# A change to a kernel

A Trainium2 kernel in raw Bass. Each change is traced through the code before it is run; then its result is given, and at the end why.

## The inputs

From the reference program:

~~~python
kernel_name = 'mk_audio_tower_d1_tok_aud1d768_r4_af593a'
~~~

The reference program's inputs, by name, type and shape:

~~~text
x: float32 [4, 120000]
L0_tok_cw0: float32 [128, 1, 10]
L0_tok_cb0: float32 [128]
L0_tok_gw0: float32 [128]
L0_tok_gb0: float32 [128]
L0_tok_cw1: float32 [128, 128, 3]
L0_tok_cb1: float32 [128]
L0_tok_gw1: float32 [128]
L0_tok_gb1: float32 [128]
L0_tok_cw2: float32 [128, 128, 3]
L0_tok_cb2: float32 [128]
L0_tok_gw2: float32 [128]
L0_tok_gb2: float32 [128]
L0_tok_cw3: float32 [128, 128, 3]
L0_tok_cb3: float32 [128]
L0_tok_gw3: float32 [128]
L0_tok_gb3: float32 [128]
L0_tok_cw4: float32 [128, 128, 3]
L0_tok_cb4: float32 [128]
L0_tok_gw4: float32 [128]
L0_tok_gb4: float32 [128]
L0_tok_cw5: float32 [128, 128, 2]
L0_tok_cb5: float32 [128]
L0_tok_gw5: float32 [128]
L0_tok_gb5: float32 [128]
L0_tok_pw: float32 [192, 128]
L0_tok_pb: float32 [192]
L0_attn_W_Q: float32 [12, 192, 64]
L0_attn_b_Q: float32 [12, 64]
L0_attn_W_K: float32 [12, 192, 64]
L0_attn_b_K: float32 [12, 64]
L0_attn_W_V: float32 [12, 192, 64]
L0_attn_b_V: float32 [12, 64]
L0_attn_W_O: float32 [12, 64, 192]
L0_attn_b_O: float32 [192]
L0_ffn_gate_w: float32 [192, 8]
L0_ffn_gate_b: float32 [8]
L0_ffn_w1: float32 [8, 192, 768]
L0_ffn_b1: float32 [8, 768]
L0_ffn_w2: float32 [8, 768, 192]
L0_ffn_b2: float32 [8, 192]
~~~

## The kernel

This version passes the check below. Parts that the changes do not touch are left out, as marked.

~~~python
from contextlib import ExitStack
import numpy as np
import concourse.bass as bass
from concourse import mybir
BATCH, SAMPLES = 4, 120000
COLS, PITCH = 125, 126
ROWS = [192, 96, 48, 24, 12, 6]
CONV_LAYERS, CH, GROUP = 6, 128, 4
TAPS0, STRIDE0 = 10, 5
PER_COL = SAMPLES // COLS
SUB, NBLK = 6, 32
WIN = STRIDE0 * (SUB - 1) + TAPS0
WSCALE = 64.0
BLK_STEP = SUB * STRIDE0
D, HEADS, DH, EXPERTS, FF = 192, 12, 64, 8, 768
D1 = D - 128
PAIRS = HEADS // 2
TOK = ROWS[5] * COLS
SEQ = TOK - 1
TT = -(-TOK // 128)
LASTM = TOK - 128 * (TT - 1)
TILES = BATCH * TT
SLOT_TILES = (BATCH * SEQ + EXPERTS * 127) // 128
ROW = 2 * D + 1
NO_TOKEN = 1 << 20
EPS = 1e-5
SCALE = DH ** -0.5
MASKED = -8.0e5
ACT_ENGINE, DVE_ENGINE = "act", "dve"
def tile_rows(i):
    return LASTM if i == TT - 1 else 128
def tower_jobs():
    jobs = []
    t = 0
    for j in range(8):
        jobs += [("conv0", (j, i), (ACT_ENGINE,)) for i in range(3)]
        while t < ROWS[1] // 8 and min(16 * t + 16, ROWS[0] - 1) // 24 <= j - 1:
            jobs.append(("conv", (1, 8 * t, (4, 4)), (ACT_ENGINE,)))
            t += 1
    while t < ROWS[1] // 8:
        jobs.append(("conv", (1, 8 * t, (4, 4)), (ACT_ENGINE,)))
        t += 1
    jobs.append(("group", (1,), (DVE_ENGINE,)))
    for layer in range(2, CONV_LAYERS):
        r = 0
        while r < ROWS[layer]:
            cut = (3, 3) if layer == 5 else (4, 4) if ROWS[layer] - r >= 8 else (4,)
            jobs.append(("conv", (layer, r, cut), (ACT_ENGINE,)))
            r += sum(cut)
        jobs.append(("group", (layer,), (DVE_ENGINE,)))
    jobs += [("embed", (0,), (DVE_ENGINE,)), ("embed", (1,), (DVE_ENGINE,))]
    jobs += [("xtr", (0,), (DVE_ENGINE,)), ("xtr", (1,), (ACT_ENGINE,)), ("xtr", (2,), (DVE_ENGINE,))]
    jobs += [("q", (), (ACT_ENGINE,)), ("k", (), (ACT_ENGINE,)), ("v", (), (ACT_ENGINE,))]
    jobs += [("s", (k,), (ACT_ENGINE,)) for k in range(2)]
    return jobs
PROBS = 3
Z_AT = TT * 128
STEPS = 2 * TT
def pair_jobs(last):
    jobs = []
    for k in range(STEPS):
        ahead = k + 2
        if ahead < STEPS:
            jobs.append(("s", (ahead,), (ACT_ENGINE,)))
        elif ahead == STEPS + 1 and not last:
            jobs.append(("s", (STEPS,), (ACT_ENGINE,)))
        if k in (TT - 1, TT) and not last:
            jobs.append(("q" if k == TT - 1 else "k", (), (ACT_ENGINE,)))
        jobs.append(("pt", (k,), (DVE_ENGINE, ACT_ENGINE) if k % TT >= 4 else (DVE_ENGINE,)))
        if k:
            jobs.append(("z", (k - 1,), (ACT_ENGINE,)))
    if not last:
        jobs.append(("s", (STEPS + 1,), (ACT_ENGINE,)))
    jobs.append(("z", (STEPS - 1,), (ACT_ENGINE,)))
    if not last:
        jobs.append(("v", (), (ACT_ENGINE,)))
    jobs.append(("zt", (), (DVE_ENGINE,)))
    return jobs
def samples_jobs():
    return [("xt", (0,), (DVE_ENGINE,)), ("xt", (1,), (DVE_ENGINE,)), ("gram", (), (DVE_ENGINE,)),
            ("taps", (), (DVE_ENGINE,)), ("chan", (), (DVE_ENGINE,)), ("group", (0,), (DVE_ENGINE,))]
def post_jobs():
    jobs = [("wo", (0,), (DVE_ENGINE,)), ("wo", (1,), (DVE_ENGINE,))]
    xt0, xt1, gram, taps, chan, group = samples_jobs()
    jobs += [xt0, xt1, gram, ("tr", (0,), (DVE_ENGINE,)), ("tr", (1,), (ACT_ENGINE,)), taps,
             ("gate", (), (DVE_ENGINE,)), chan, group]
    return jobs
def setup_jobs():
    jobs = [("cwt", (l,), (DVE_ENGINE,)) for l in range(1, CONV_LAYERS)]
    jobs += [("cw0t", (), (ACT_ENGINE,)), ("pwt", (), (ACT_ENGINE,))] + samples_jobs()
    return jobs + [("pad", (), (ACT_ENGINE,))] * (-len(jobs) % 4)
SETUP, TOWER, PAIR, LAST_PAIR, POST, MOE = range(6)
JOBS = {SETUP: setup_jobs(), TOWER: tower_jobs(), PAIR: pair_jobs(False), LAST_PAIR: pair_jobs(True),
        POST: post_jobs()}
def ring_length(phase):
    return sum(job[0] != "z" for job in JOBS[phase])
while (ring_length(TOWER) + ring_length(LAST_PAIR) + ring_length(POST)) % 4:
    JOBS[POST].append(("pad", (), (DVE_ENGINE,)))
assert ring_length(SETUP) % 4 == 0 and ring_length(PAIR) % 4 == 0
PHASES = (SETUP, TOWER, PAIR, LAST_PAIR, POST)
def ring_positions(phase):
    positions, r, of_pt = [], 0, {}
    for kind, args, _ in JOBS[phase]:
        if kind == "z":
            positions.append(of_pt[args])
            continue
        if kind == "pt":
            of_pt[args] = r
        positions.append(r)
        r += 1
    return positions
RING = {f: ring_positions(f) for f in PHASES}
RING0 = {SETUP: 0, TOWER: 0, PAIR: ring_length(TOWER), LAST_PAIR: ring_length(TOWER),
         POST: ring_length(TOWER) + ring_length(LAST_PAIR)}
def slot_of(phase, n):
    return RING0[phase] + RING[phase][n]
def readers(phase, engine):
    return sum(engine in job[2] for job in JOBS[phase])
NORM_CHUNKS = {1: [9] + [8] * 10 + [7], 2: [9] + [8] * 4 + [7], 3: [9, 8, 7], 4: [9, 3], 5: [6]}
SPLITS = [(0, d) for d in range(24)] + [(l, c) for l in range(1, 5) for c in range(len(NORM_CHUNKS[l]))]
STAGES = 4
def low_engine(layer, piece):
    if layer == 0:
        return DVE_ENGINE if piece % 3 == 2 else "pool"
    return "pool" if piece % 2 else DVE_ENGINE
COUNTS = {
    "ps_full": tuple(len(JOBS[f]) for f in PHASES),
    "act_freed": tuple(readers(f, ACT_ENGINE) for f in PHASES),
    "dve_freed": tuple(readers(f, DVE_ENGINE) for f in PHASES),
    "x_loaded": (32, 32, 0, 0, 0),
    "var_ready": (1, CONV_LAYERS, 0, 0, 2),
    "rstd_ready": (1, CONV_LAYERS, 0, 0, 2),
    "x_split": (2, 0, 0, 0, 1),
    "channel_stats": (1, CONV_LAYERS - 1, 0, 0, 1),
    "affine_ready": (1, CONV_LAYERS - 1, 0, 0, 1),
    "norm_done": (0, sum(len(c) for c in NORM_CHUNKS.values()), 0, 0, 0),
    "hi_done": (0, len(SPLITS), 0, 0, 0),
    "lo_dve": (0, sum(low_engine(*u) == DVE_ENGINE for u in SPLITS), 0, 0, 0),
# ... lines 139 to 149 left out
    "head1_stacked": (0, 64, 64, 0, 0),
    "smax_done": (0, 2, STEPS, STEPS - 2, 0),
    "rinv_ready": (0, 0, STEPS, STEPS, 0),
    "h1_ready": (0, 0, 0, 0, 1),
    "scratch_stored": (16, 0, 0, 0, 64),
    "dve_step": (14, 35, STEPS, STEPS - 2, 16),
}
def lows(engine, unit):
    return sum(low_engine(*u) == engine for u in SPLITS[:SPLITS.index(unit) + 1])
def split_unit_of(layer, row):
    if layer == 0:
        return (0, 3 * (row // 24) + 2)
    return (layer, next(c for c in range(len(NORM_CHUNKS[layer])) if row < sum(NORM_CHUNKS[layer][:c + 1])))
def at(sem, phase, k, b=None, pr=None):
    setup, *each = COUNTS[sem]
    tower, pair, last_pair, post = each
    before_last = tower + (PAIRS - 1) * pair
# ... lines 167 to 175 left out
def act_order(phase):
    order, held = [], None
    for n, (kind, args, who) in enumerate(JOBS[phase]):
        if ACT_ENGINE not in who:
            continue
        if kind == "s" and phase in (PAIR, LAST_PAIR):
            if held is not None:
                order.append(held)
            held = n
            continue
        order.append(n)
        if kind == "z" and held is not None:
            order.append(held)
            held = None
    assert held is None
    return order
ACT_ORDER = {f: act_order(f) for f in PHASES}
def freed(phase, engine, n):
    if engine == ACT_ENGINE and phase in (PAIR, LAST_PAIR):
        return ACT_ORDER[phase].index(n) + 1
    return sum(engine in job[2] for job in JOBS[phase][:n + 1])
def norm_chunk_of(layer, row):
    before = sum(len(NORM_CHUNKS[i]) for i in range(1, layer))
    edge = 0
    for n, rows in enumerate(NORM_CHUNKS[layer]):
        edge += rows
        if row < edge:
            return before + n + 1
def job_index(phase, kind, args):
    return next(n for n, job in enumerate(JOBS[phase]) if job[0] == kind and job[1] == args)
def exp_done(phase, k):
    if k < 2 and phase != TOWER:
        return k - 1
    return freed(phase, ACT_ENGINE, job_index(phase, "s", (k,)))
def transposed_before(phase, k):
    if k < 0:
        return job_index(PAIR, "pt", (k + STEPS,)) + 1 - len(JOBS[PAIR])
    return job_index(phase, "pt", (k,)) + 1
def audio_tower(nc, ins, out):
    fp32, fp16, bf16, i32 = mybir.dt.float32, mybir.dt.float16, mybir.dt.bfloat16, mybir.dt.int32
    ALU, ACT, AX = mybir.AluOpType, mybir.ActivationFunctionType, mybir.AxisListType
    h1_dram = nc.dram_tensor("h1_scratch", (TILES, 128, D), fp32, kind="Internal").ap()
    x2_dram = nc.dram_tensor("x2_scratch", (TILES, 128, D), fp32, kind="Internal").ap()
    slot_dram = nc.dram_tensor("slot_scratch", (SLOT_TILES * 128, ROW), fp32, kind="Internal").ap()
    ctx = ExitStack()
    with ctx:
        def sb(name, shape, dt=fp32):
            return ctx.enter_context(nc.sbuf_tensor(name, shape, dt))
        def sem(name):
            return ctx.enter_context(nc.semaphore(name))
# ... lines 226 to 267 left out
        neg_half = sb("neg_half", [128, TT])
        smax = sb("smax", [128, STEPS])
        nmax = sb("nmax", [128, STEPS])
        rsum = sb("rsum", [128, STEPS])
        rinv = sb("rinv", [128, STEPS])
        logits = sb("logits", [128, TT, EXPERTS])
        pick = sb("pick", [128, TT, EXPERTS])
# ... lines 275 to 278 left out
        xt = sb("xt", [3 * WIN, NBLK, PITCH], fp16)
        H0, Y1 = (ROWS[0] + 1) * PITCH, (ROWS[1] + 1) * PITCH
        STAGE = 8 * PITCH
        ARENA = H0 + Y1 + STAGES * STAGE
        arena = sb("arena", [128, ARENA])
        stage = arena[:, H0 + Y1:ARENA].rearrange("p (s n) -> p s n", s=STAGES)
        def rows_at(first, layer):
            return arena[:, first:first + (ROWS[layer] + 1) * PITCH]
        Y2, Y3, Y4, Y5 = Y1, H0 + 49 * PITCH, 30 * PITCH, H0 + 80 * PITCH
        ys = [None, rows_at(H0, 1), rows_at(Y2, 2), rows_at(Y3, 3), rows_at(Y4, 4), rows_at(Y5, 5)]
        hs = []
        for l, first in enumerate((0, 0, H0, 0, H0)):
            both = rows_at(first, l).bitcast(fp16)
            n = (ROWS[l] + 1) * PITCH
            hs.append((both[:, 0:n], both[:, n:2 * n]))
        cursor = [0]
        def take(n):
            a = arena[:, cursor[0]:cursor[0] + n]
            cursor[0] += n
            return a
# ... lines 299 to 329 left out
        before = take(128)
# ... lines 331 to 351 left out
        for _ in range(2):
            xtile.append(take(D))
            rest.append(take(D + 1))
            xe0.append(take(128))
            xe1.append(take(128))
            hid.append(take(FF))
            hidt.append(take(FF).rearrange("p (c t) -> p c t", c=FF // 128))
            out_tile.append(take(D))
        assert cursor[0] <= ARENA - EXPERTS * (FF + PAIRS * D + D), cursor[0]
        ps = ctx.enter_context(nc.psum_tensor("ps", [128, 8 * 512], fp32))
        def slot(n):
            return ps[:, (n % 4) * 1024:(n % 4 + 1) * 1024]
        def bank(n, i):
            return ps[:, (n % 4) * 1024 + 512 * i:(n % 4) * 1024 + 512 * i + 512]
        S = {name: sem(name) for name in COUNTS}
# ... lines 367 to 383 left out
        N_CONSTS = 15
        N_MOE_CONSTS = 12
        block = ctx.enter_context(nc.Block())
        def wait(eng, name, phase, k, b=None, pr=None):
            assert at(name, phase, k, 0, 0) > 0, (name, phase, k)
            eng.wait_ge(S[name], at(name, phase, k, b, pr))
        def first_layer_rows(a, piece):
            j, i = piece // 3, piece % 3
            rows = a[:, 24 * j * PITCH:24 * (j + 1) * PITCH].rearrange("p (k m c) -> p m k c", m=SUB, c=PITCH)
            return rows[:, 2 * i:2 * i + 2, :, :]
        def split_views(layer, piece):
            if layer == 0:
                src = stage[:, piece % STAGES, :].rearrange("p (m k c) -> p m k c", m=2, c=PITCH)
                return src, first_layer_rows(hs[0][0], piece), first_layer_rows(hs[0][1], piece)
            r = sum(NORM_CHUNKS[layer][:piece])
            cut = slice(r * PITCH, (r + NORM_CHUNKS[layer][piece]) * PITCH)
            return ys[layer][:, cut], hs[layer][0][:, cut], hs[layer][1][:, cut]
        n_weight_dmas = 0
        @block.sync
        def _(sp):
            nonlocal n_weight_dmas
            def load(dst, src):
                nonlocal n_weight_dmas
                sp.dma_start(dst, src, allow_slow_non_contiguous=True).then_inc(weights_loaded, 16)
                n_weight_dmas += 1
            def col(a):
                return a.rearrange("(p a) -> p a", a=1)
# ... lines 411 to 424 left out
            for n, name in enumerate("QKV"):
                for hh in range(2):
                    load(bqkv[DH * hh:DH * hh + DH, n, :],
                         ins[f"L0_attn_b_{name}"].rearrange("(a h) m -> h m a", h=2)[hh, :, :])
            def load_pair(pr):
                for n, name in enumerate("QKV"):
                    w = ins[f"L0_attn_W_{name}"].rearrange("(a h) d m -> a d h m", h=2)
                    for buf, rows in ((wqkv0, (0, 128)), (wqkv1[0:D1], (128, D)), (wqkv1[D1:128], (128, D))):
                        if isinstance(pr, int):
                            src = w[pr, rows[0]:rows[1], :, :]
                        else:
                            src = w[bass.ds(pr, 1), rows[0]:rows[1], :, :].rearrange("a d h m -> (a d) h m")
                        sp.dma_start(buf[:, n, :].rearrange("p (h m) -> p h m", h=2), src
                                     ).then_inc(S["w_loaded"], 16)
            def stack_heads(phase, b, pr=None):
                wait(sp, "parts_ready", phase, 1, b, pr)
                for hh in range(2):
                    if hh == 1 and phase == PAIR:
                        wait(sp, "ps_full", phase, job_index(phase, "s", (STEPS - 1,)) + 1, b, pr)
                    rows = slice(DH * hh, DH * hh + DH)
                    for part in range(2):
                        half = slice(DH * part, DH * part + DH)
                        sp.dma_start(q_stack[half, hh, :], q_parts[rows, part, :]
                                     ).then_inc(S[f"head{hh}_stacked"], 16)
                        sp.dma_start(k_stack[half, hh, :, :], k_parts[rows, :, :]
                                     ).then_inc(S[f"head{hh}_stacked"], 16)
            load_pair(0)
            sp.wait_ge(S["w_split"], 1)
# ... lines 453 to 457 left out
            def store_tokens(b):
                wait(sp, "h1_ready", POST, 1, b)
                for src, dst in ((h, h1_dram), (xn, x2_dram)):
                    full = dst[bass.ds(b * TT, TT - 1), :, :].rearrange("t p d -> p t d")
                    sp.dma_start(full, src[:, 0:TT - 1, :]).then_inc(S["scratch_stored"], 16)
                    last = dst[bass.ds(b * TT + TT - 1, 1), 0:LASTM, :].rearrange("t p d -> p t d")
                    sp.dma_start(last, src[0:LASTM, TT - 1:TT, :]).then_inc(S["scratch_stored"], 16)
# ... lines 465 to 478 left out
            def load_experts(some):
                for e in some:
                    sp.dma_start(w1b[0:D1, e, :], ins["L0_ffn_w1"][e, 128:D, :]).then_inc(experts_loaded, 16)
                    sp.dma_start(w2[:, e, :, :], ins["L0_ffn_w2"][e, :, :].rearrange("(c p) d -> p c d", p=128)
                                 ).then_inc(experts_loaded, 16)
# ... lines 484 to 509 left out
            def load_x(i, par, first=False):
                j = i * 2 + par
                if not first:
                    sp.wait_ge(xt_full, j - 1)
                sp.dma_start(xtile[par], slot_dram[bass.ds(j * 128, 128), 0:D]).then_inc(xtile_loaded[par], 16)
            def load_rest(i, par, first=False):
                j = i * 2 + par
                if not first:
                    sp.wait_ge(out_scattered[par], i * 16)
                    sp.wait_ge(scatter_begun[par], i)
                sp.dma_start(rest[par], slot_dram[bass.ds(j * 128, 128), D:ROW]).then_inc(rest_loaded[par], 16)
# ... lines 521 to 541 left out
            def const(ins_, wait_last=True):
                steps[0] += 1
                ins_.then_inc(consts_ready, 1)
                if wait_last:
                    pool.wait_ge(consts_ready, steps[0])
# ... lines 547 to 566 left out
            def load_samples(b):
                x = ins["x"][b:b + 1, :] if isinstance(b, int) else ins["x"][bass.ds(b, 1), :]
                rows = x.rearrange("a (p n) -> (a p) n", n=PER_COL)
                pool.dma_start(xa[0:COLS, 0:PER_COL], rows).then_inc(S["x_loaded"], 16)
                pool.dma_start(xa[0:COLS - 1, PER_COL:PER_COL + STRIDE0], rows[1:COLS, 0:STRIDE0]
                               ).then_inc(S["x_loaded"], 16)
# ... lines 573 to 585 left out
            def group_rstd(phase, k, b=None):
                wait(pool, "var_ready", phase, k, b)
                g.tensor_tensor(tmp[:, 2:3], tmp[:, 1:2], neg_half[:, 0:1], ALU.pow).then_inc(S["rstd_ready"], 1)
            def split_next(b, pr):
                wait(pool, "head1_stacked", PAIR, 0, b, pr)
                once = ones_col[:, :].to_broadcast([128, TOK])
                for kind, full, parts in (("q", q_full, q_parts), ("k", k_full, k_parts)):
                    wait(pool, "act_freed", PAIR, freed(PAIR, ACT_ENGINE, job_index(PAIR, kind, ())), b, pr)
                    g.tensor_tensor(parts[:, 0, :], full, once, ALU.mult).then_inc(S[f"{kind}_high"], 1)
                    wait(pool, f"{kind}_high", PAIR, 1, b, pr)
                    last = g.tensor_tensor(parts[:, 1, :], full, parts[:, 0, :], ALU.subtract)
                last.then_inc(S["parts_ready"], 1)
# ... lines 598 to 602 left out
                def low_parts(layer):
                    for unit in SPLITS:
                        if unit[0] == layer and low_engine(*unit) == "pool":
                            wait(pool, "hi_done", TOWER, SPLITS.index(unit) + 1, b)
                            src, high, low = split_views(*unit)
                            g.tensor_tensor(low, src, high, ALU.subtract).then_inc(S["lo_pool"], 1)
# ... lines 609 to 628 left out
            def moe_const(ins_):
                steps[0] += 1
                ins_.then_inc(moe_consts, 1)
                pool.wait_ge(moe_consts, steps[0])
# ... lines 633 to 657 left out
            def scatter_out(i, par):
                j = i * 2 + par
                pool.wait_ge(rest_loaded[par], i * 16 + 16)
                pool.wait_ge(y_taken, j + 1)
                g.tensor_tensor(carry[:, par:par + 1], ones_col[:, :], ones_col[:, :], ALU.mult
                                ).then_inc(scatter_begun[par], 1)
                pool.indirect_dma_start(out=out.rearrange("b s d -> (b s) d"),
                                        out_offset=bass.IndirectOffsetOnAxis(
                                            ap=rest[par][:, D:D + 1].bitcast(mybir.dt.uint32), axis=0),
                                        in_=out_tile[par], in_offset=None, bounds_check=BATCH * SEQ - 1,
                                        oob_is_err=False).then_inc(out_scattered[par], 16)
# ... lines 669 to 673 left out
        def _(act):
            a = nc.scalar
            def jobs_of(phase):
                for n in ACT_ORDER[phase]:
                    kind, args, who = JOBS[phase][n]
                    yield slot_of(phase, n), n, kind, args
# ... lines 680 to 687 left out
                else:
                    a.activation(spare[:, n + 10:n + 11], bank(g, 0)[:, 0:1], ACT.Copy).then_inc(S["act_freed"], 1)
            def normalise(layer, b):
                wait(act, "affine_ready", TOWER, layer, b)
                r = 0
                for rows in NORM_CHUNKS[layer]:
                    src = ys[layer][:, r * PITCH:(r + rows) * PITCH]
                    dst = src
                    if layer == 5:
                        src = src.rearrange("p (r c) -> p r c", c=PITCH)[:, :, 0:COLS]
                        dst = h5t.rearrange("p (c r) -> p r c", r=rows)
                    a.activation(dst, src, ACT.Gelu_apprx_tanh, bias=affine[:, 1:2], scale=affine[:, 0:1]
                                 ).then_inc(S["norm_done"], 1)
                    r += rows
            def attention_job(phase, g, n, kind, args, b, pr=None):
                if kind == "s":
                    (k,) = args
                    i, k_ = k % TT, k % STEPS
                    m = tile_rows(i)
                    if phase != TOWER:
                        wait(act, "ps_full", phase, transposed_before(phase, k - PROBS), b, pr)
                    wait(act, "smax_done", phase, k + 1 if phase == TOWER else k - 1, b, pr)
                    a.activation(prob[k % PROBS][0:m, 0:128 * i + m], slot(g)[0:m, 0:128 * i + m], ACT.Exp,
                                 bias=nmax[0:m, k_:k_ + 1], scale=SCALE, accum_out=rsum[0:m, k_:k_ + 1]
                                 ).then_inc(S["act_freed"], 1)
                    return
                wait(act, "ps_full", phase, n + 1, b, pr)
                if kind in ("q", "k"):
                    if phase == PAIR:
                        wait(act, "parts_ready", phase, 0, b, pr)
                    dst, w = (q_parts, 0) if kind == "q" else (k_parts, 1)
                    src = slot(g).rearrange("p (k n) -> p k n", k=2)[:, :, 0:TOK // 2]
                    bias = bqkv[:, w, 0:1] if phase == TOWER else bqkv[:, w, bass.ds(pr + 1, 1)]
                    full = q_full if kind == "q" else k_full
                    if phase == TOWER:
                        a.activation(dst[:, 0, :].rearrange("p (k n) -> p k n", k=2), src, ACT.Identity, bias=bias,
                                     scale=1.0 / WSCALE)
                    a.activation(full.rearrange("p (k n) -> p k n", k=2), src, ACT.Identity, bias=bias,
                                 scale=1.0 / WSCALE).then_inc(S["act_freed"], 1)
                elif kind == "v":
                    src = slot(g).rearrange("p (t c) -> p t c", c=128)
                    a.activation(vt[:, 0:TT, :], src[:, 0:TT, :], ACT.Copy, scale=1.0 / WSCALE
                                 ).then_inc(S["act_freed"], 1)
                elif kind == "pt":
                    (k,) = args
                    i = k % TT
                    m = tile_rows(i)
                    src = slot(g).rearrange("p (t c) -> p t c", c=128)
                    if i == 4:
                        a.activation(probt[k % 2][:, 4, 0:m], src[:, 4, 0:m], ACT.Copy
                                     ).then_inc(S["act_freed"], 1)
                    else:
                        a.activation(probt[k % 2][:, 4:6, 0:m], src[:, 4:6, 0:m], ACT.Copy
                                     ).then_inc(S["act_freed"], 1)
                else:
                    assert kind == "z"
                    (k,) = args
                    i, hh = k % TT, k // TT
                    m = tile_rows(i)
                    wait(act, "rinv_ready", phase, k + 1, b, pr)
                    a.activation(z[0:m, i, DH * hh:DH * hh + DH], slot(g)[0:m, Z_AT:Z_AT + DH], ACT.Copy,
                                 scale=rinv[0:m, k:k + 1]).then_inc(S["act_freed"], 1)
            with act.Fori(0, BATCH) as b:
                layer = 0
                for g, n, kind, args in jobs_of(TOWER):
                    if kind == "conv":
                        if args[0] > 1 and args[1] == 0:
                            normalise(args[0] - 1, b)
                        layer, r, cut = args
                        wait(act, "ps_full", TOWER, n + 1, b)
                        rows = cut[0]
                        dst = ys[layer][:, r * PITCH:(r + sum(cut)) * PITCH]
                        src = slot(g).rearrange("p (k n) -> p k n", k=2)[:, 0:len(cut), 0:rows * PITCH]
                        a.activation(dst.rearrange("p (k n) -> p k n", k=len(cut)), src, ACT.Identity,
                                     scale=1.0 / WSCALE).then_inc(S["act_freed"], 1)
                    elif kind == "conv0":
# ... lines 764 to 798 left out
            def take_hidden(j, par):
                act.wait_ge(hid_full, j + 1)
                src = slot(1 + par).rearrange("p (k n) -> p k n", k=2)[:, :, 0:FF // 2]
                a.activation(hid[par].rearrange("p (k n) -> p k n", k=2), src, ACT.Gelu).then_inc(hid_taken, 1)
            def take_hidt_end(j, par):
                act.wait_ge(hidt_full, j + 1)
                a.activation(hidt[par][:, 4:6, :], bank(1 + par, 1)[:, 0:256].rearrange("p (c t) -> p c t", c=2),
                             ACT.Copy).then_inc(hidt_taken_act, 1)
# ... lines 807 to 814 left out
        def _(dve):
            v = nc.vector
            state = {"phase": SETUP, "n": 0, "b": None, "pr": None}
            def enter(phase, b=None, pr=None):
                state.update(phase=phase, n=0, b=b, pr=pr)
            def step(ins_):
                state["n"] += 1
                ins_.then_inc(S["dve_step"], 1)
                dve.wait_ge(S["dve_step"], at("dve_step", state["phase"], state["n"], state["b"], state["pr"]))
            def carry_wait():
                v.memset(spare[:, 3:4], 0.0)
            def leave():
                index = PHASES.index(state["phase"])
                assert state["n"] == COUNTS["dve_step"][index], (index, state["n"])
            v.memset(xa[:, :], 0.0).then_inc(S["x_split"], 1)
            v.memset(cw0pad, 0.0).then_inc(pads_ready, 1)
# ... lines 831 to 859 left out
            def group_stats(layer, pieces, b):
                step(last_bn[0])
                carry_wait()
                step(v.bn_aggr(mv[:, :], bn[:, 0:pieces, :].rearrange("p n s -> p (n s)")))
                step(v.tensor_tensor(ms[:, 0:1], mv[:, 0:1], channel_par[:, 0, layer:layer + 1], ALU.add))
                v.scalar_tensor_tensor(out=ms[:, 1:2], in0=ms[:, 0:1], scalar=ms[:, 0:1], in1=mv[:, 1:2],
                                       op0=ALU.mult, op1=ALU.add).then_inc(S["channel_stats"], 1)
# ... lines 867 to 911 left out
            def take_token_rows(g, part, in1, last_inc=True):
                if part == 0:
                    for k in range(2):
                        last = v.tensor_tensor(h[:, 2 * k:2 * k + 2, :],
                                               bank(g, k)[:, 0:2 * D].rearrange("p (t d) -> p t d", t=2),
                                               in1(2 * k, 2, 128), ALU.add)
                else:
                    v.tensor_tensor(h[:, 4, :], bank(g, 0)[:, 0:D], in1(4, 1, 128), ALU.add)
                    last = v.tensor_tensor(h[0:LASTM, 5, :], bank(g, 0)[0:LASTM, D:2 * D], in1(5, 1, LASTM),
                                           ALU.add)
                last.then_inc(S["dve_freed"], 1)
            def halo(layer, b):
                r = ROWS[layer] * PITCH
                high, low = hs[layer]
                v.tensor_copy(high[:, r:r + PITCH], high[:, 1:1 + PITCH])
                v.tensor_copy(low[:, r:r + PITCH], low[:, 1:1 + PITCH]).then_inc(S["halo_done"], 1)
            def split(unit, b):
                src, high, low = split_views(*unit)
                n = SPLITS.index(unit) + 1
                v.tensor_copy(high, src).then_inc(S["hi_done"], 1)
                if low_engine(*unit) == DVE_ENGINE:
                    dve.wait_ge(S["hi_done"], at("hi_done", TOWER, n, b))
                    v.tensor_tensor(low, src, high, ALU.subtract).then_inc(S["lo_dve"], 1)
            def wait_split(unit, b):
                wait(dve, "hi_done", TOWER, SPLITS.index(unit) + 1, b)
                for engine, name in ((DVE_ENGINE, "lo_dve"), ("pool", "lo_pool")):
                    if lows(engine, unit):
                        wait(dve, name, TOWER, lows(engine, unit), b)
            def attention_job(phase, n, kind, args, b, pr=None):
                g = slot_of(phase, n)
                wait(dve, "ps_full", phase, n + 1, b, pr)
                if kind in ("q", "k"):
                    wait(dve, "act_freed", phase, freed(phase, ACT_ENGINE, n), b, pr)
                    full, dst = (q_full, q_parts) if kind == "q" else (k_full, k_parts)
                    last = v.tensor_tensor(dst[:, 1, :], full, dst[:, 0, :], ALU.subtract)
                    if kind == "k":
                        last.then_inc(S["parts_ready"], 1)
                elif kind == "s":
                    (k,) = args
                    i, k_ = k % TT, k % STEPS
                    m = tile_rows(i)
                    step(v.reduce_max(smax[0:m, k_:k_ + 1], slot(g)[0:m, 0:128 * i + m], AX.X))
                    v.tensor_scalar(nmax[0:m, k_:k_ + 1], smax[0:m, k_:k_ + 1], -SCALE, None, ALU.mult
                                    ).then_inc(S["smax_done"], 1)
                elif kind == "pt":
                    (k,) = args
                    i = k % TT
                    m = tile_rows(i)
                    src = slot(g).rearrange("p (t c) -> p t c", c=128)
                    w = min(i + 1, 4)
                    v.tensor_copy(probt[k % 2][:, 0:w, 0:m], src[:, 0:w, 0:m]).then_inc(S["dve_freed"], 1)
                    wait(dve, "act_freed", phase, exp_done(phase, k), b, pr)
                    v.reciprocal(rinv[0:m, k:k + 1], rsum[0:m, k:k + 1]).then_inc(S["rinv_ready"], 1)
                else:
                    assert kind == "zt"
                    a = PAIRS - 1 if pr is None else pr
                    dst = zt[:, a, 0:TOK] if pr is None else zt[:, bass.ds(a, 1), 0:TOK].rearrange("p a t -> p (a t)")
                    bias = bqkv[:, 2, a:a + 1] if pr is None else bqkv[:, 2, bass.ds(a, 1)]
                    v.tensor_scalar(dst, slot(g)[:, 0:TOK], bias, None, ALU.add).then_inc(S["dve_freed"], 1)
            last_bn = [None]
            def split_samples(phase, b=None):
                wait(dve, "x_loaded", phase, 32 if phase == SETUP else 0, b)
                main = xa[:, 0:PER_COL].rearrange("p (n k) -> p n k", k=BLK_STEP)
                tail = xa[:, BLK_STEP:BLK_STEP + PER_COL].rearrange("p (n k) -> p n k", k=BLK_STEP)[:, :, 0:WIN - BLK_STEP]
                v.tensor_copy(xstack[:, :, 0:BLK_STEP], main)
                step(v.tensor_copy(xstack[:, :, BLK_STEP:WIN], tail))
                v.tensor_tensor(xstack[:, :, WIN:WIN + BLK_STEP], main, xstack[:, :, 0:BLK_STEP], ALU.subtract)
                v.tensor_tensor(xstack[:, :, WIN + BLK_STEP:2 * WIN], tail, xstack[:, :, BLK_STEP:WIN], ALU.subtract)
                v.tensor_copy(xstack[:, :, 2 * WIN:3 * WIN], xstack[:, :, 0:WIN]).then_inc(S["x_split"], 1)
            def samples_job(phase, n, b=None):
# ... lines 982 to 995 left out
                elif kind == "chan":
                    wait(dve, "ps_full", phase, n + 1, b)
                    count = float(COLS * ROWS[0] - 1)
                    bias = channel_par[:, 0, 0:1]
                    v.tensor_scalar(ms[:, 0:1], bank(g, 0)[:, TAPS0:TAPS0 + 1], 1.0 / count, bias, ALU.mult,
# ... lines 1001 to 1019 left out
            with dve.Fori(0, BATCH) as b:
                enter(TOWER, b)
                pieces = 0
                for n, (kind, args, who) in enumerate(JOBS[TOWER]):
# ... lines 1024 to 1027 left out
                    elif kind == "group":
# ... lines 1029 to 1032 left out
                        if 1 <= layer <= 4:
                            r = 0
                            for c, rows in enumerate(NORM_CHUNKS[layer]):
                                wait(dve, "norm_done", TOWER, norm_chunk_of(layer, r), b)
                                split((layer, c), b)
                                r += rows
                            if layer < 4:
                                wait_split((layer, 0), b)
                                halo(layer, b)
                    elif kind == "conv":
                        layer, r, cut = args
                        if layer == 1 and r == 0:
                            wait_split((0, 0), b)
                            halo(0, b)
                        wait(dve, "act_freed", TOWER, freed(TOWER, ACT_ENGINE, n), b)
                        rows = ys[layer].rearrange("p (r c) -> p r c", c=PITCH)
                        for c in cut:
                            if r + c == ROWS[layer]:
                                v.bn_stats(bn[:, pieces, :], rows[:, r:r + c - 1, 0:COLS])
                                last_bn[0] = v.bn_stats(bn[:, pieces + 1, :], rows[:, r + c - 1, 0:COLS - 1])
# ... lines 1053 to 1127 left out
            def chain(ins_):
                total[0] += 1
                ins_.then_inc(S["dve_step"], 1)
                dve.wait_ge(S["dve_step"], at("dve_step", MOE, total[0]))
# ... lines 1132 to 1157 left out
            def take_xt(j, par):
                dve.wait_ge(xt_full, j + 1)
                v.tensor_copy(xe0[par], bank(0, par)[:, 0:128])
                v.tensor_copy(xe1[par][0:D1, :], bank(0, par)[0:D1, 128:256]).then_inc(xt_taken, 1)
            def take_hidt(j, par):
                dve.wait_ge(hidt_full, j + 1)
                v.tensor_copy(hidt[par][:, 0:4, :], bank(1 + par, 0).rearrange("p (c t) -> p c t", c=4)
                              ).then_inc(hidt_taken_dve, 1)
            def take_y(i, par, first=False):
                j = i * 2 + par
                dve.wait_ge(y_full, j + 1)
                dve.wait_ge(rest_loaded[par], i * 16 + 16)
                if not first:
                    dve.wait_ge(out_scattered[par], i * 16)
                v.tensor_tensor(out_tile[par], bank(3, par)[:, 0:D], rest[par][:, 0:D], ALU.add
                                ).then_inc(y_taken, 1)
            def two_tiles(i, first=False, last=False):
                j = i * 2
                take_hidt(j, 0)
                take_xt(j + 2, 0)
                if not last:
                    take_xt(j + 3, 1)
                take_hidt(j + 1, 1)
                take_y(i, 0, first)
                take_y(i, 1, first)
# ... lines 1183 to 1191 left out
        def _(pe):
# ... lines 1193 to 1214 left out
            def carry_wait(g):
                t.transpose(bank(g, 0)[:, 384:512], ident[:, :], ident[:, :])
# ... lines 1217 to 1219 left out
                def before(n):
                    kinds = ["xt", "gram", "taps", "chan", "group"]
                    return job_index(phase, kinds[kinds.index(kind) - 1], ())
# ... lines 1223 to 1286 left out
            def token_transposes(g, part):
                for i in range(TT):
                    m = tile_rows(i)
                    if part == 0:
                        last = t.transpose(slot(g)[:, 128 * i:128 * i + m], xn[0:m, i, 0:128], ident[0:m, 0:m])
                    else:
                        last = t.transpose(slot(g)[0:D1, 128 * i:128 * i + m], xn[0:m, i, 128:D], ident[0:m, 0:m])
                return last
            def projection_terms(w, cols):
                x_high, x_low, x_rest = (xt_parts[:, a, cols] for a in range(3))
                return [(w0_parts[:, 0, w, :], x_high), (w0_parts[:, 0, w, :], x_low),
                        (w0_parts[:, 1, w, :], x_high), (w1_high[:, w, :], x_rest),
                        (w1_low[:, w, :], xt_parts[0:D1, 2, cols])]
            def attention_job(phase, n, kind, args, b, pr=None):
# ... lines 1301 to 1308 left out
                        wait(pe, "act_freed", TOWER, freed(TOWER, ACT_ENGINE, n - 1), b)
                    w = 0 if kind == "q" else 1
                    for k in range(2):
                        cols = slice(k * TOK // 2, (k + 1) * TOK // 2)
                        terms = projection_terms(w, cols)
                        for m, (weights, x) in enumerate(terms):
                            last = t.matmul(bank(g, k)[:, 0:TOK // 2], weights, x, start=m == 0,
                                            stop=m == len(terms) - 1)
                elif kind == "v":
                    for i in range(TT):
                        m = tile_rows(i)
                        terms = projection_terms(2, slice(128 * i, 128 * i + m))
                        for k, (weights, x) in enumerate(terms):
                            last = t.matmul(slot(g)[0:m, 128 * i:128 * i + 128], x, weights, start=k == 0,
                                            stop=k == len(terms) - 1)
                elif kind == "s":
                    (k,) = args
                    i, hh = k % TT, k % STEPS // TT
                    m = tile_rows(i)
                    if k in (0, STEPS):
                        wait(pe, "head0_stacked", phase, 64, b, pr)
                    if k == TT:
                        wait(pe, "head1_stacked", phase, 0, b, pr)
                    q = q_stack[:, hh, 128 * i:128 * i + m]
                    end = 128 * i + m
                    for lo in range(0, end, 512):
                        hi = min(lo + 512, end)
                        diagonal = lo <= 128 * i < hi
                        t.matmul(slot(g)[0:m, lo:hi], q, k_stack[:, hh, 0, lo:hi], start=True, stop=False)
                        last = t.matmul(slot(g)[0:m, lo:hi], q, k_stack[:, hh, 1, lo:hi], start=False,
                                        stop=not diagonal)
                        if diagonal:
                            last = t.matmul(slot(g)[0:m, 128 * i:end], ident_b[0:m, 0:m], causal_b[0:m, 0:m],
                                            start=False, stop=True)
                elif kind == "pt":
                    (k,) = args
                    i = k % TT
                    m = tile_rows(i)
                    wait(pe, "act_freed", phase, exp_done(phase, k), b, pr)
                    for c in range(i + 1):
                        kk = tile_rows(c)
                        last = t.transpose(slot(g)[0:kk, 128 * c:128 * c + m],
                                           prob[k % PROBS][0:m, 128 * c:128 * c + kk], ident[0:m, 0:m])
                elif kind == "z":
                    (k,) = args
                    i, hh = k % TT, k // TT
                    m = tile_rows(i)
                    if k == 0:
                        wait(pe, "act_freed", phase, 0, b, pr)
                    done = job_index(phase, "pt", (k,))
                    wait(pe, "dve_freed", phase, freed(phase, DVE_ENGINE, done), b, pr)
                    if i >= 4:
                        wait(pe, "act_freed", phase, freed(phase, ACT_ENGINE, done), b, pr)
                    for c in range(i + 1):
                        kk = tile_rows(c)
                        last = t.matmul(slot(g)[0:m, Z_AT:Z_AT + DH], probt[k % 2][0:kk, c, 0:m],
                                        vt[0:kk, c, DH * hh:DH * hh + DH], start=c == 0, stop=c == i)
                else:
                    assert kind == "zt"
                    done = job_index(phase, "z", (STEPS - 1,))
                    wait(pe, "act_freed", phase, freed(phase, ACT_ENGINE, done), b, pr)
                    for i in range(TT):
                        m = tile_rows(i)
                        last = t.transpose(slot(g)[:, 128 * i:128 * i + m], z[0:m, i, :], ident[0:m, 0:m])
                last.then_inc(S["ps_full"], 1)
            with pe.Fori(0, BATCH) as b:
                for n, (kind, args, who) in enumerate(JOBS[TOWER]):
# ... lines 1376 to 1386 left out
                    elif kind == "group":
                        wait(pe, "channel_stats", TOWER, args[0], b)
                        last = t.matmul(bank(g, 0)[:, 0:2], group_avg[:, :], ms[:, :], start=True, stop=True)
                    elif kind == "conv":
                        layer, r, cut = args
                        taps = 2 if layer == 5 else 3
                        parts = [a.rearrange("p (r c) -> p r c", c=PITCH) for a in hs[layer - 1]]
                        terms = [(tap, w, 0) for tap in range(taps) for w in (0, 1)]
                        terms += [(tap, 0, 1) for tap in range(taps)]
                        for k, c in enumerate(cut):
                            need = 2 * (r + c) - 2 + taps - 1
                            if need >= ROWS[layer - 1]:
                                wait(pe, "halo_done", TOWER, layer, b)
                                need = ROWS[layer - 1] - 1
                            unit = split_unit_of(layer - 1, need)
                            wait(pe, "hi_done", TOWER, SPLITS.index(unit) + 1, b)
                            for tap, w, x in terms:
                                if (tap, w, x) == (0, 0, 1):
                                    for engine, name in ((DVE_ENGINE, "lo_dve"), ("pool", "lo_pool")):
                                        wait(pe, name, TOWER, lows(engine, unit), b)
                                f = 2 * r + tap
                                last = t.matmul(bank(g, k)[:, 0:c * PITCH].rearrange("p (r c) -> p r c", c=PITCH),
                                                cwt[layer][:, w, tap, :], parts[x][:, f:f + 2 * c - 1:2, :],
                                                start=(tap, w, x) == terms[0], stop=(tap, w, x) == terms[-1])
                            r += c
                    elif kind == "embed":
                        if args[0] == 0:
                            wait(pe, "norm_done", TOWER, 24, b)
                        tiles = range(4) if args[0] == 0 else range(4, TT)
                        for q, i in enumerate(tiles):
                            m = tile_rows(i)
                            last = t.matmul(bank(g, q // 2)[0:m, (q % 2) * D:(q % 2 + 1) * D],
                                            h5t[:, 128 * i:128 * i + m], pwt[:, :], start=True, stop=True)
                    else:
                        assert kind == "xtr"
                        if args[0] == 0:
                            wait(pe, "xn_ready", TOWER, 1, b)
                        for i in range(TT):
                            m = tile_rows(i)
                            last = t.transpose(bank(g, 0).bitcast(fp16)[:, 128 * i:128 * i + m],
                                               xn_parts[0:m, i, args[0], :], ident_h[0:m, 0:m])
                    last.then_inc(S["ps_full"], 1)
                with pe.Fori(0, PAIRS - 1) as pr:
                    for n, (kind, args, who) in enumerate(JOBS[PAIR]):
                        attention_job(PAIR, n, kind, args, b, pr)
# ... lines 1432 to 1473 left out
            def make_xt(i, par):
                pe.wait_ge(xtile_loaded[par], i * 16 + 16)
                t.transpose(bank(0, par)[:, 0:128], xtile[par][:, 0:128], ident[:, :])
                t.transpose(bank(0, par)[0:D1, 128:256], xtile[par][:, 128:D], ident[:, :]).then_inc(xt_full, 1)
# ... lines 1478 to 1490 left out
            def make_hidt(j, par):
                pe.wait_ge(hid_taken, j + 1)
                for c in range(FF // 128):
                    last = t.transpose(slot(1 + par)[:, 128 * c:128 * c + 128], hid[par][:, 128 * c:128 * c + 128],
                                       ident[:, :])
                last.then_inc(hidt_full, 1)
            def make_y(e, j, par, first=False):
                pe.wait_ge(hidt_taken_dve, j + 1)
                pe.wait_ge(hidt_taken_act, j + 1)
                if not first:
                    pe.wait_ge(y_taken, j - 1)
                dst = bank(3, par)[:, 0:D]
                for c in range(FF // 128):
                    w = w2[:, bass.ds(e, 1), c, :].rearrange("p a d -> p (a d)")
                    t.matmul(dst, hidt[par][:, c, :], w, start=c == 0, stop=False)
                t.matmul(dst, ones[0:1, :], b2[0:1, bass.ds(e, 1), :].rearrange("p a d -> p (a d)"), start=False,
                         stop=True).then_inc(y_full, 1)
            def expert_of(j):
                return pe.value_load(tile_expert[0:1, bass.ds(j, 1)] if not isinstance(j, int)
                                     else tile_expert[0:1, j:j + 1], min_val=0, max_val=EXPERTS - 1)
            def two_tiles(i, first=False, last=False):
                j = i * 2
                experts = [expert_of(j), expert_of(j + 1)]
                make_hidden(experts[0], j, 0, first)
                make_hidden(experts[1], j + 1, 1, first)
                make_hidt(j, 0)
                make_xt(i + 1, 0)
                if not last:
                    make_xt(i + 1, 1)
                make_hidt(j + 1, 1)
                make_y(experts[0], j, 0, first)
                make_y(experts[1], j + 1, 1, first)
# ... lines 1523 to 1535 left out
_INS = (["x"] + [f"L0_tok_{p}{l}" for l in range(CONV_LAYERS) for p in ("cw", "cb", "gw", "gb")]
        + ["L0_tok_pw", "L0_tok_pb"] + [f"L0_attn_{p}_{q}" for q in "QKVO" for p in ("W", "b")]
        + ["L0_ffn_gate_w", "L0_ffn_gate_b", "L0_ffn_w1", "L0_ffn_b1", "L0_ffn_w2", "L0_ffn_b2"])
def kernel(**inputs):
# ... lines 1540 to 1543 left out
    for name in _INS:
        a = np.ascontiguousarray(inputs[name])
        arrays[f"in_{name}"] = a
        args[name] = nc.dram_tensor(f"in_{name}", a.shape, mybir.dt.from_np(a.dtype), kind="ExternalInput").ap()
    out = nc.dram_tensor("out", (BATCH, SEQ, D), mybir.dt.float32, kind="ExternalOutput").ap()
# ... lines 1549 to 1552 left out
~~~

## The check

Each version is built for the chip and then run in the instruction-level simulator with its race detector on. The run must end, and the outputs must be finite and agree with the reference within bounds. A version can fail by a data race, a semaphore race, a deadlock, NaN or inf, wrong values, a read of memory that it has not written, or a refusal by the build. The simulator fills memory that was never written with NaN and refuses most reads of bytes that still belong to an earlier tile. The race detector takes semaphore waits and drains, with what follows from them, as order. Queue order serves between TensorE's matmuls and transposes, except in the row-tile case below; on another engine it does not order a compute instruction's write after an earlier compute instruction's read, whatever the distance. It also counts as data races, when nothing orders them, two engines on one PSUM bank and 32-partition quadrant, reads included; two matmuls from different row tiles of one tiling mode into one bank and quadrant; and two Pool instructions in which different Q7 cores both read or both write the same 16 partitions, the cores being counted from each operand's start partition. A wait on an engine's compute instruction covers its earlier compute instructions. Most reads of SBUF or PSUM bytes last written under another tensor's name are refused, padding included.

## Change 1, to the kernel above

~~~diff
--- before.py
+++ after.py
@@ -37,14 +37,15 @@
         while t < ROWS[1] // 8 and min(16 * t + 16, ROWS[0] - 1) // 24 <= j - 1:
             jobs.append(("conv", (1, 8 * t, (4, 4)), (ACT_ENGINE,)))
             t += 1
-    while t < ROWS[1] // 8:
+    while t < ROWS[1] // 8 - 1:
         jobs.append(("conv", (1, 8 * t, (4, 4)), (ACT_ENGINE,)))
         t += 1
+    jobs += [("conv", (1, r, (4,)), (ACT_ENGINE,)) for r in (ROWS[1] - 8, ROWS[1] - 4)]
     jobs.append(("group", (1,), (DVE_ENGINE,)))
     for layer in range(2, CONV_LAYERS):
         r = 0
         while r < ROWS[layer]:
-            cut = (3, 3) if layer == 5 else (4, 4) if ROWS[layer] - r >= 8 else (4,)
+            cut = (3, 3) if layer == 5 else (2, 2) if r == 0 else (4, 4) if ROWS[layer] - r >= 8 else (4,)
             jobs.append(("conv", (layer, r, cut), (ACT_ENGINE,)))
             r += sum(cut)
         jobs.append(("group", (layer,), (DVE_ENGINE,)))
@@ -55,6 +56,7 @@
     return jobs
 PROBS = 3
 Z_AT = TT * 128
+TILE_ORDER = (0, 4, 1, 5, 2, 3)
 STEPS = 2 * TT
 def pair_jobs(last):
     jobs = []
@@ -66,7 +68,7 @@
             jobs.append(("s", (STEPS,), (ACT_ENGINE,)))
         if k in (TT - 1, TT) and not last:
             jobs.append(("q" if k == TT - 1 else "k", (), (ACT_ENGINE,)))
-        jobs.append(("pt", (k,), (DVE_ENGINE, ACT_ENGINE) if k % TT >= 4 else (DVE_ENGINE,)))
+        jobs.append(("pt", (k,), (DVE_ENGINE, ACT_ENGINE) if TILE_ORDER[k % TT] >= 4 else (DVE_ENGINE,)))
         if k:
             jobs.append(("z", (k - 1,), (ACT_ENGINE,)))
     if not last:
@@ -116,7 +118,7 @@
     return RING0[phase] + RING[phase][n]
 def readers(phase, engine):
     return sum(engine in job[2] for job in JOBS[phase])
-NORM_CHUNKS = {1: [9] + [8] * 10 + [7], 2: [9] + [8] * 4 + [7], 3: [9, 8, 7], 4: [9, 3], 5: [6]}
+NORM_CHUNKS = {1: [5, 4] + [8] * 10 + [7], 2: [5, 4] + [8] * 4 + [7], 3: [5, 4, 8, 7], 4: [6, 6], 5: [6]}
 SPLITS = [(0, d) for d in range(24)] + [(l, c) for l in range(1, 5) for c in range(len(NORM_CHUNKS[l]))]
 STAGES = 4
 def low_engine(layer, piece):
@@ -702,7 +704,7 @@
             def attention_job(phase, g, n, kind, args, b, pr=None):
                 if kind == "s":
                     (k,) = args
-                    i, k_ = k % TT, k % STEPS
+                    i, k_ = TILE_ORDER[k % TT], k % STEPS
                     m = tile_rows(i)
                     if phase != TOWER:
                         wait(act, "ps_full", phase, transposed_before(phase, k - PROBS), b, pr)
@@ -730,7 +732,7 @@
                                  ).then_inc(S["act_freed"], 1)
                 elif kind == "pt":
                     (k,) = args
-                    i = k % TT
+                    i = TILE_ORDER[k % TT]
                     m = tile_rows(i)
                     src = slot(g).rearrange("p (t c) -> p t c", c=128)
                     if i == 4:
@@ -742,7 +744,7 @@
                 else:
                     assert kind == "z"
                     (k,) = args
-                    i, hh = k % TT, k // TT
+                    i, hh = TILE_ORDER[k % TT], k // TT
                     m = tile_rows(i)
                     wait(act, "rinv_ready", phase, k + 1, b, pr)
                     a.activation(z[0:m, i, DH * hh:DH * hh + DH], slot(g)[0:m, Z_AT:Z_AT + DH], ACT.Copy,
@@ -948,14 +950,14 @@
                         last.then_inc(S["parts_ready"], 1)
                 elif kind == "s":
                     (k,) = args
-                    i, k_ = k % TT, k % STEPS
+                    i, k_ = TILE_ORDER[k % TT], k % STEPS
                     m = tile_rows(i)
                     step(v.reduce_max(smax[0:m, k_:k_ + 1], slot(g)[0:m, 0:128 * i + m], AX.X))
                     v.tensor_scalar(nmax[0:m, k_:k_ + 1], smax[0:m, k_:k_ + 1], -SCALE, None, ALU.mult
                                     ).then_inc(S["smax_done"], 1)
                 elif kind == "pt":
                     (k,) = args
-                    i = k % TT
+                    i = TILE_ORDER[k % TT]
                     m = tile_rows(i)
                     src = slot(g).rearrange("p (t c) -> p t c", c=128)
                     w = min(i + 1, 4)
@@ -1323,7 +1325,7 @@
                                             stop=k == len(terms) - 1)
                 elif kind == "s":
                     (k,) = args
-                    i, hh = k % TT, k % STEPS // TT
+                    i, hh = TILE_ORDER[k % TT], k % STEPS // TT
                     m = tile_rows(i)
                     if k in (0, STEPS):
                         wait(pe, "head0_stacked", phase, 64, b, pr)
@@ -1342,7 +1344,7 @@
                                             start=False, stop=True)
                 elif kind == "pt":
                     (k,) = args
-                    i = k % TT
+                    i = TILE_ORDER[k % TT]
                     m = tile_rows(i)
                     wait(pe, "act_freed", phase, exp_done(phase, k), b, pr)
                     for c in range(i + 1):
@@ -1351,7 +1353,7 @@
                                            prob[k % PROBS][0:m, 128 * c:128 * c + kk], ident[0:m, 0:m])
                 elif kind == "z":
                     (k,) = args
-                    i, hh = k % TT, k // TT
+                    i, hh = TILE_ORDER[k % TT], k // TT
                     m = tile_rows(i)
                     if k == 0:
                         wait(pe, "act_freed", phase, 0, b, pr)
~~~

### Trace

1. Hunks in order.
 - `tower_jobs`: the last layer 1 pair of conv cuts becomes two `(4,)` jobs, and layers 2-4 start with `(2, 2)`. This touches ring positions, `ps_full`/`act_freed` counts and `bn` pieces.
 - `TILE_ORDER = (0, 4, 1, 5, 2, 3)` is new.
 - `pair_jobs`: ACT becomes a reader of `pt` when the reordered tile is 4 or 5.
 - `NORM_CHUNKS`: layers 1-3 split their 9-row chunk into 5, 4, and layer 4 becomes 6, 6. This touches `norm_done`, `hi_done`, `lo_dve`, `lo_pool`.
 - ACT `s`, `pt`, `z`; DVE `s`, `pt`; PE `s`, `pt`, `z`: `i` comes from `TILE_ORDER`. These touch `prob`, `probt`, `rsum`, `z` and the slots.

2. Layer 1 jobs. In the j loop the test is `min(16 * t + 16, 191) // 24 <= j - 1`. At j=7, t=9 gives 160//24=6 and is admitted; t=10 gives 7 and is not. The while loop then adds t=10 (row 80), and the two new jobs cover rows 88 and 92. Coverage is 96 rows in 13 jobs. For row 92, `need` is 2*96-2+2=192, so the PE takes the `halo_done` branch.

3. Layers 2-5. Layer 2: (2,2) at 0, (4,4) at 4, 12, 20, 28, 36, (4,) at 44, which is 48 rows in 7 jobs, formerly 6. Layer 3: rows 0, 4, 12, 20, 4 jobs, formerly 3. Layer 4: rows 0 and 4, 2 jobs. Layer 5: one job. Layer 1 still makes 24+1 bn pieces, the largest count; layer 2 makes 14, so `bn` needs no more room than before.

4. Ring length. The old tower was 24+12+1+7+4+3+2+2+3+3+2=63; it is now 66. LAST_PAIR has 10 s, 12 pt, 1 zt = 23, and POST has 11. The old sum 97 took 3 pads; the new sum is 100 and takes none. PAIR stays at 28. Both modular conditions hold. `slot_free` is left out; its inputs are derived from `JOBS`.

5. Do the norm chunks still cover each layer? Layer 1: 5+4+80+7=96. Layer 2: 9+32+7=48. Layer 3: 24. Layer 4: 12. The counts are 13, 7, 4, 2, 1, in total 27; formerly 12, 6, 3, 2, 1 = 24. `COUNTS["norm_done"]` and `SPLITS` follow by formula.

6. Does a conv read past the split it waits for? Layer 2, first cut: need=2*2-2+2=4, chunk 0 (rows 0-4). Second cut: need=8, chunk 1 (rows 5-8). Layer 2, row 12, first cut: need=32, found by `split_unit_of` through cumulative sums. Layer 5 first cut: need=2*3-2+1=5, chunk 0 of [6,6]; the second needs 11, chunk 1. Both low-part waits use `lows(engine, unit)`. `halo` reads elements 1 to 126, inside the first 5 rows, behind `wait_split((layer, 0), b)`. These close.

7. Are all users of the chunk counts derived? DVE splits use `norm_chunk_of(layer, r)`, which gives 1, 2, ... up to 26 for layer 4's second chunk. PE `embed`, however, has a constant: `wait(pe, "norm_done", TOWER, 24, b)`. Under the old table chunk 24 was layer 5's only chunk. Under the new one, layers 1-3 sum to 13+7+4=24, layer 4 gives 25 and 26, and layer 5 gives 27. The wait is therefore met at the end of layer 3's normalisation.

8. What does `embed` read? `h5t[:, 128 * i:128 * i + m]`. Its writer is ACT `normalise(5)`: `dst = h5t.rearrange("p (c r) -> p r c", r=rows)`, whose increment is number 27.

9. Does another wait on the PE cover increment 27? Before `embed` 0 the PE runs `group` 5, which waits on `channel_stats` 5. That statistic comes from DVE, and `normalise` first waits on `affine_ready` 5, so the activation lies downstream of this PE matmul. The ring slot of `embed` 0 is four positions back, which is the second layer 4 conv; that of `embed` 1 is `group` 4. Even conv 5's ACT read comes before `normalise(5)`. Slot reuse therefore supplies no order to this write, whatever form the omitted helper gives it. The Trainium skill's overview page says that engines run in parallel and synchronise only through semaphores, so nothing orders the ACT write of `h5t` before the PE read. At b=0 the PE can proceed straight from `group` 5 to `embed`, while ACT still needs the statistics chain and the Gelu.

10. `TILE_ORDER` remainder. `prob[k % PROBS]`, `probt[k % 2]`, `rsum` and `rinv` stay indexed by k, and producer and consumer use the same i. At k=1, i=4: DVE copies four tiles in bank 0, ACT copies tile 4 in bank 1. PE `z` waits on `dve_freed`, and with `i >= 4` also on `act_freed`, then writes columns 768:832. At k=3, i=5 the same path runs with m=110. At k=5, i=3, no ACT reader is listed and the transposes stay in bank 0. Each i appears once per head, so `z` is fully written before `zt`.

11. Could ACT `pt` at k=1 deadlock? `act_order` gives s2, pt1, z0, s3, z1, s4, pt3, z2, s5. PE `pt` 1 needs the earlier phase's s result, and PE `pt` 3 needs s3, which is emitted before pt3. At k=7 the order is s7, s8, pt7, z6, s9, and s7 is done first. No cycle appears.

12. Partitions 110-127 of tile 5 are copied by ACT at i=5 but never read by `z` (`0:kk`). The tower's 504-column conv cuts have written those PSUM columns on all partitions.

13. Weighing: the reordering and the conv cuts hold. The stale constant 24 removes the only order between ACT's `h5t` write and PE's `embed` read on every schedule. On the first trip the early read may also see unwritten bytes and bring NaN, but the unordered pair itself is what the detector is expected to name: a data race on `h5t`.

Verdict before the run: it fails with a data race (chance of passing: 3 in 100).

### Result

The version failed with a data race.

~~~text
RaceCondition: Single-core race (core 0)
WRITE(arena) without proper synchronization with prior op READ(arena) which is PE instruction #645, but this WRITE is only synchronized with PE instructions through #644.
Prior Instruction I-4537 :  PE Matmult wait:S[norm_done]>=R[PE_tmp_4534] out=[dt.float32@ps_set:[[4096, 128], [1, 192]]] in=[dt.float32@pwt_set:[[192, 128], [1, 192]], dt.float32@arena_set:[[40572, 128], [1, 128]]] start_tensor_calc=True stop_tensor_calc=True tile_size=(128, 128) tile_position=(0, 0) 
Current Instruction I-1372 : ACT Activation wait:S[affine_ready]>=R[Activation_tmp_1369] out=[dt.float32@arena_set:[[40572, 128], [1, 6], [6, 125]]] in=[dt.float32@arena_set+34398:[[40572, 128], [126, 6], [1, 125]], dt.float32@affine_set+1:[[2, 128], [1, 1]], dt.float32@affine_set:[[2, 128], [1, 1]], 0] func=ActivationFunctionType.Gelu_apprx_tanh  update:S[norm_done]++1
~~~

## Trying a fix

Steps 7 to 9 found it. I-4537 is `embed`'s matmul reading `h5t` at the start of `arena`, its `norm_done` wait stopping at 24. I-1372 is `normalise(5)`'s Gelu, increment 27. The detector names the pair as a write after PE #645, ordered only through #644. The wait must require layer 5's own chunk.

~~~diff
--- before.py
+++ after.py
@@ -1414,5 +1414,5 @@
                     elif kind == "embed":
                         if args[0] == 0:
-                            wait(pe, "norm_done", TOWER, 24, b)
+                            wait(pe, "norm_done", TOWER, norm_chunk_of(5, 0), b)
                         tiles = range(4) if args[0] == 0 else range(4, TT)
                         for q, i in enumerate(tiles):
~~~

`norm_chunk_of(5, 0)` is 13+7+4+2+1 = 27, the batch's last increment, so `embed` 0 reads `h5t` only after the Gelu wrote it, and `embed` 1 follows on the PE. No cycle arises: `normalise(5)` needs `affine_ready` 5, fed by `group` 5, which precedes `embed`. The total of 27 per trip is unchanged. Left over is a fault the early stop hid, in the new tile order or where POST lost its three pads; the printed waits for both look sound. Chance of passing: 88 in 100.

The patched version passed the check.

The run confirms that waiting for increment 27 cures the fault, and no second fault stood behind it in this check; the patched version was not run on a chip. It adds no more order than the read of `h5t` needs, keeps the whole change, and gives up only the overlap of `embed` with `normalise(5)`, which was the fault. No other printed wait names the old chunk total.

## Why change 1 failed

A wait for at least a count orders a reader only after the increments up to that count. Before the change the literal in `wait(pe, "norm_done", TOWER, 24, b)` protected these lines, because 12+6+3+2+1 = 24 made it layer 5's only chunk. The rule that nothing but such a wait joins two engines is the Trainium skill's, on its overview page.

A chip would be harmed too. `h5t` shares the arena's start with `hs[3]`, so the PE could multiply old fp16 split bits in place of layer 5's output (not run).

The trace in hindsight. The forecast of a data race on `h5t` was right, and steps 7 to 9 decided it. Step 13 is false at "may also see unwritten bytes and bring NaN": the message puts `h5t` at arena offset 0, 750 floats, where the high half of `hs[3]`, 25*126 fp16 or 1575 floats, was already written, so the bytes are stale. Step 11 is false at "s7, s8, pt7": in PAIR, `k` and z5 stand between s7 and s8, and in LAST_PAIR z5 does; its no-cycle result holds. The definition of `h5t` was left out, and the message settles its place. The patched version keeps the new tile order and conv cuts and passed, which bears out the conclusions of steps 6 and 10 to 12 for this check.

To carry over. When a change alters the number or the order of the increments of a counting semaphore, look for waits whose count is a literal, and recount which increment each now stands for.
